# A change to a kernel

A Trainium2 kernel in Tile for eight cores. Each change is traced through the code before it is run; then its result is given, and at the end why.

## The inputs

From the reference program:

~~~python
kernel_name = 'mk_adj_preln_d4_adj_r2_9d6167'
~~~

The reference program's inputs, by name, type and shape, before any split over the cores:

~~~text
x: bfloat16 [4096, 128]
adj: bfloat16 [4096, 4096]
L0_gnn_t: bfloat16 [1]
L0_gnn_alpha: bfloat16 [1]
L0_gnn_W: bfloat16 [128, 128]
L0_gnn_b: bfloat16 [128]
L1_gnn_ff0_w: bfloat16 [2, 128, 128]
L1_gnn_ff1_w: bfloat16 [2, 128, 128]
L1_gnn_attn_w: bfloat16 [2, 256]
L1_gnn_g1: bfloat16 [128]
L1_gnn_b1: bfloat16 [128]
L1_gnn_g2: bfloat16 [128]
L1_gnn_b2: bfloat16 [128]
L2_gnn_cmt_weight: bfloat16 [4096]
L2_gnn_W: bfloat16 [128, 128]
L2_gnn_a: bfloat16 [256]
~~~

## The kernel

This version passes the check below. Parts that the changes do not touch are left out, as marked.

~~~python
import math
from concourse import mybir
import concourse.bass as bass
BF = mybir.dt.bfloat16
F32 = mybir.dt.float32
ALU = mybir.AluOpType
ACT = mybir.ActivationFunctionType
GROUPS = [list(range(8))]
PW = 134
NA = 3
ON_ACT = (0, 1, 4, 6, 8, 11, 13)
CLAMP = 25.0
# ... lines 13 to 16 left out
def kernel(tc, ins, outs):
    nc = tc.nc
    V, S, G, T = nc.vector, nc.scalar, nc.gpsimd, nc.tensor
# ... lines 20 to 27 left out
def network(tc, ins, outs, safe, flag):
    nc = tc.nc
    V, S, G, T = nc.vector, nc.scalar, nc.gpsimd, nc.tensor
    adj, x = ins["adj"], ins["x"]
    with tc.sbuf_pool(name="sb", bufs=1) as sb, tc.sbuf_pool(name="wk", bufs=2) as wk, \
            tc.psum_pool(name="pacc", bufs=1) as pacc, tc.psum_pool(name="pm", bufs=4) as pm:
        def bank(dt=F32, n=512):
            return pm.tile([128, n], dt, name="bank")
# ... lines 36 to 56 left out
        for c in range(8):
# ... lines 58 to 62 left out
            with nc.allow_non_contiguous_dma(reason="tiny vectors"):
                if c == 5:
                    late.append(nc.sync.dma_start(out=ff0[:], in_=ins["L1_gnn_ff0_w"][:, :, :].rearrange("k o f -> o k f")))
                    late.append(nc.sync.dma_start(out=aw[:], in_=ins["L1_gnn_attn_w"][:, :].rearrange("k (s c) -> c k s", s=2)))
                    for i, n in enumerate(["g1", "b1", "g2", "b2"]):
                        late.append(nc.sync.dma_start(out=gb[:, i:i + 1], in_=ins["L1_gnn_" + n][:].unsqueeze(1)))
                if c == 7:
                    late.append(nc.sync.dma_start(out=ff1[:], in_=ins["L1_gnn_ff1_w"][:, :, :].rearrange("k o f -> o k f")))
                    late.append(nc.sync.dma_start(out=w2[:], in_=ins["L2_gnn_W"][:, :]))
                    late.append(nc.sync.dma_start(out=a2[:], in_=ins["L2_gnn_a"][:].rearrange("(s c) -> c s", s=2)))
        warm = sb.tile([128, 128], BF, name="warm")
        V.memset(warm[:], 0.0)
        def warm_up(n, rhs=None):
            p = bank(F32, 128)
            for i in range(n):
                T.matmul(p[:], warm[:], warm[:] if rhs is None else rhs, start=True, stop=True)
        warm_up(34)
        ident = sb.tile([128, 128], BF, name="ident")
        V.memset(ident[:], 0.0)
        G.affine_select(out=ident[:], in_=ident[:], pattern=[[-1, 128]], compare_op=ALU.not_equal, fill=1.0, base=0, channel_multiplier=1)
        cst = sb.tile([128, 6], F32, name="cst")
        V.memset(cst[:, 0:1], 1e-5)
        V.memset(cst[:, 1:2], 16384 * 1e-10)
        V.memset(cst[:, 2:3], -1.0)
        V.memset(cst[:, 3:4], 4e-5)
        V.memset(cst[:, 4:5], -1.0 - math.log(2.0))
        V.memset(cst[:, 5:6], 16384 * 1e-5)
        eps, eps2, m1, eps4, melu, epsg = (cst[:, i:i + 1] for i in range(6))
        bad = sb.tile([128, 31], F32, name="bad")
        one_row = sb.tile([1, 128], BF, name="one_row")
        G.memset(one_row[:], 1.0)
        tiny_row = sb.tile([1, 129], BF, name="tiny_row")
        G.memset(tiny_row[:], 0.0)
        G.memset(tiny_row[:, 128:129], 1e-30)
        if safe:
            ident32 = sb.tile([128, 128], F32, name="ident32")
            V.tensor_copy(ident32[:], ident[:])
        def bc(t):
            return t.unsqueeze(2).broadcast_to((128, 4, 128))
        def stats(src, mv, q):
            st = wk.tile([128, 6], F32, name="st", bufs=4)
            V.bn_stats(st[:], src)
            V.bn_aggr(mv[:, q, :], st[:])
        def add_mean(out, a, b, sign, mean=None):
            t = wk.tile([128, 2], F32, name="rowsum", bufs=4)
            V.scalar_tensor_tensor(out=out, in0=a, scalar=1.0, in1=b, op0=ALU.mult, op1=ALU.add, accum_out=t[:, 0:1])
            mean = t[:, 1:2] if mean is None else mean
            V.tensor_scalar(out=mean, in0=t[:, 0:1], scalar1=sign / 128, scalar2=None, op0=ALU.mult)
            return mean
        def exchange(evs, emit):
            with tc.collective(replica_groups=GROUPS, shared_outs=[e[:] for e in evs], sems=len(evs)) as cc:
                incs = [cc.remote_dma_broadcast_einops(e[:], emit(i), remote_sem=cc.sems[i], repeat="R p f -> S p R f") for i, e in enumerate(evs)]
                for i, e in enumerate(evs):
                    cc.wait_inc(cc.sems[i], incs[i], acquire=[e[:]])
        def evset(name, w=PW, n=4):
            return [sb.tile([128, 8, w], BF, name=f"{name}{i}", tag=f"ev{w}_{i}", bufs=2 if w == PW else 1) for i in range(n)]
        def rsqrt(mvv, name, bias, scale=1.0):
            sd = wk.tile([128, 4], F32, name="sd")
            S.activation(out=sd[:], in_=mvv, func=ACT.Ln, bias=bias, scale=scale)
# ... lines 122 to 127 stand in the diff
        tmpw = sb.tile([128, 2, 128], F32, name="tmpw")
        C2 = sb.tile([128, 128], BF, name="C2")
        b1rep = sb.tile([128, 128], BF, name="b1rep")
        b2rep = sb.tile([128, 128], BF, name="b2rep")
        G.tensor_tensor(out=tmpw[:, 0, :], in0=ident[:], in1=ident[:, 127:128].broadcast_to((128, 128)), op=ALU.subtract)
        G.tensor_scalar(out=tmpw[:, 1, :], in0=ident[:], scalar1=1.0, scalar2=-1.0 / 128, op0=ALU.mult, op1=ALU.add)
        G.tensor_copy(C2[:], tmpw[:, 1, :])
        nident = sb.tile([128, 128], BF, name="nident")
        G.tensor_scalar(out=nident[:], in0=ident[:], scalar1=-1.0, scalar2=1.0, op0=ALU.mult, op1=ALU.add)
        G.tensor_copy(g32[:], gb[:])
        G.tensor_scalar(out=Lg[:], in0=tmpw[:, 0, :], scalar1=g32[:, 0:1], scalar2=1.0, op0=ALU.mult, op1=ALU.mult)
        G.tensor_copy(Lg[:, 127:128], gb[:, 1:2])
        G.tensor_scalar(out=Lc[:], in0=tmpw[:, 1, :], scalar1=g32[:, 0:1], scalar2=1.0, op0=ALU.mult, op1=ALU.mult)
        G.tensor_copy(b1rep[:], gb[:, 1:2].broadcast_to((128, 128)))
        G.tensor_copy(b2rep[:], gb[:, 3:4].broadcast_to((128, 128)))
# ... lines 143 to 177 left out
        ra = sb.tile([128, 2, 4], F32, name="ra")
        pay0 = sb.tile([128, 4, PW], BF, name="pay0")
        own0 = sb.tile([128, 4, PW], BF, name="own0")
        G.memset(pay0[:, :, 129:PW], 0.0)
        mv0 = sb.tile([128, 4, 2], F32, name="mv0")
        g0 = sb.tile([128, 4, 128], BF, name="g0")
        st0 = sb.tile([128, 4, 6], F32, name="st0")
        V.tensor_copy(al2[:, 0:1], al[:])
        for stage, q in [(0, 0), (0, 1), (1, 0), (0, 2), (1, 1), (2, 0), (0, 3), (1, 2), (2, 1), (1, 3), (2, 2), (2, 3)]:
            if stage == 0:
                V.bn_stats(st0[:, q, :], x_own[:, q, :])
            elif stage == 1:
                V.bn_aggr(mv0[:, q, :], st0[:, q, :])
            else:
                V.tensor_scalar(out=g0[:, q, :], in0=x_own[:, q, :], scalar1=mv0[:, q, 0:1], scalar2=0.0, op0=ALU.subtract, op1=ALU.max)
        rs0 = rsqrt(mv0[:, :, 1], "rs0", eps)
        V.tensor_scalar(out=ab[:, 0, :], in0=bb[:], scalar1=al2[:, 0:1], scalar2=None, op0=ALU.mult)
        V.tensor_copy(pay0[:, :, 128:129], al2[:, 0:1].unsqueeze(1).broadcast_to((128, 4, 1)))
        V.tensor_scalar(out=ra[:, 0, :], in0=rs0[:], scalar1=al2[:, 0:1], scalar2=None, op0=ALU.mult)
        ev0 = evset("ev0")
        pt = [bank(BF, 256) for _ in range(2)]
        for q in range(4):
            T.transpose(pt[q // 2][:, (q % 2) * 128:(q % 2) * 128 + 128], g0[:, q, :], ident[:])
        gT0 = sb.tile([128, 512], BF, name="gT0")
        V.tensor_copy(gT0[:, 0:256], pt[0][:])
        S.copy(gT0[:, 256:512], pt[1][:])
        l0_tr(0, (0,))
        pv0 = bank()
        for q in range(4):
            T.matmul(pv0[:, q * 128:(q + 1) * 128], gT0[:, q * 128:(q + 1) * 128], w0T[:], start=True, stop=True)
        def emit0(q):
            last = V.scalar_tensor_tensor(out=pay0[:, q, 0:128], in0=pv0[:, q * 128:(q + 1) * 128], scalar=ra[:, 0, q:q + 1], in1=ab[:, 0, :], op0=ALU.mult, op1=ALU.add)
# ... lines 210 to 215 left out
        V.tensor_scalar(out=al2[:, 1:2], in0=al2[:, 0:1], scalar1=-1.0, scalar2=1.0, op0=ALU.mult, op1=ALU.add)
        V.tensor_scalar(out=al1e[:], in0=al2[:, 1:2], scalar1=1e-30, scalar2=None, op0=ALU.add)
        V.tensor_scalar(out=ra[:, 1, :], in0=rs0[:], scalar1=al2[:, 1:2], scalar2=None, op0=ALU.mult)
        l0_tr(1)
        V.tensor_copy(own0[:, :, 128:129], al1e[:].unsqueeze(1).broadcast_to((128, 4, 1)))
        V.tensor_scalar(out=ab[:, 1, :], in0=bb[:], scalar1=al1e[:], scalar2=None, op0=ALU.mult)
        for q in range(4):
            V.scalar_tensor_tensor(out=own0[:, q, 0:128], in0=pv0[:, q * 128:(q + 1) * 128], scalar=ra[:, 1, q:q + 1], in1=ab[:, 1, :], op0=ALU.mult, op1=ALU.add)
# ... lines 224 to 227 left out
            t = sb.tile([128, 128], BF, name=name)
            S.copy(t[:], p[:])
            return t
        Wp, ff1c, br1 = [sb.tile([128, 129], BF, name=f"Wp{k}") for k in range(2)], [], []
        for k in range(2):
            G.tensor_copy(Wp[k][:, 128:129], ident[:, 127:128])
        wc = sb.tile([128, 4], BF, name="wc")
        gbias = sb.tile([128, 2], F32, name="gbias")
        gsum = sb.tile([128, 2], F32, name="gsum")
        Rall = sb.tile([128, 2, 130], BF, name="Rall")
        Rs = [Rall[:, k, :] for k in range(2)]
        W2 = sb.tile([128, 130], BF, name="W2")
        G.tensor_copy(W2[:, 0:128], w2[:])
        fTs, fgs = [], []
        w2T = sb.tile([128, 128], BF, name="w2T")
        def weights_scores():
            p = bank(BF, 256)
            for k in range(2):
                T.transpose(p[:, k * 128:(k + 1) * 128], ff0[:, k, :], ident[:])
            S.copy(Rall[:, :, 0:128], p[:].rearrange("p (k n) -> p k n", k=2))
            p2 = bank(F32, 4)
            for k in range(2):
                T.matmul(p2[:, 2 * k:2 * k + 2], ff0[:, k, :], aw[:, k, :], start=True, stop=True)
            V.tensor_copy(Rall[:, :, 128:130], p2[:].rearrange("p (k n) -> p k n", k=2))
            yield
            p4 = bank(F32, 8)
            for k in range(2):
                T.matmul(p4[:, 2 * k:2 * k + 2], Lc[:], Rs[k][:, 128:130], start=True, stop=True)
                T.matmul(p4[:, 4 + 2 * k:6 + 2 * k], b1rep[:], Rs[k][:, 128:130], start=True, stop=True)
            V.tensor_copy(wc[:].rearrange("p (n k) -> p k n", k=2), p4[:, 0:4].rearrange("p (k n) -> p k n", n=2))
            V.tensor_reduce(out=gsum[:], in_=p4[:, 4:8].rearrange("p (k n) -> p k n", n=2), axis=mybir.AxisListType.X, op=ALU.add)
        def weights_values(part):
            for k in range(2 if part == 0 else 0):
                p = bank(BF, 128)
                T.transpose(p[:], ff1[:, k, :], ident[:])
                t = sb.tile([128, 128], BF, name=f"ff1T{k}")
                S.copy(t[:], p[:])
                fTs.append(t)
                fg = sb.tile([128, 128], BF, name=f"fg{k}")
                S.activation(out=fg[:], in_=p[:], func=ACT.Copy, scale=g32[:, 2:3])
                fgs.append(fg)
            for k in range(2 if part == 0 else 0):
                p = bank(F32, 128)
                T.matmul(p[:], Lg[:], Rs[k][:, 0:128], start=True, stop=True)
                S.copy(Wp[k][:, 0:128], p[:])
            if part == 2:
                p = bank(BF, 128)
                T.transpose(p[:], w2[:], ident[:])
                S.copy(w2T[:], p[:])
            if part in (0, 2):
                return
            if part == 3:
                weights_tail(1)
                return
# ... lines 282 to 285 left out
        def weights_tail(k):
# ... lines 287 to 289 left out
            S.activation(out=br[:], in_=p[:], func=ACT.Copy, scale=0.5, bias=0.5)
# ... lines 291 to 339 left out
        mv1 = sb.tile([128, 4, 2], F32, name="mv1")
        g1 = sb.tile([128, 4, 128], BF, name="g1")
# ... lines 342 to 344 left out
        sg = sb.tile([128, 2, 4], F32, name="sg")
# ... lines 346 to 351 left out
        def x1_stage(stage, q):
            sl = slice(q * 128, (q + 1) * 128)
            if stage == 0:
                V.reciprocal(dinv[:, q:q + 1], o0[q][:, 128:129])
                t2s[q] = wk.tile([128, 128], F32, name="t2", bufs=4)
                S.activation(out=t2s[q][:], in_=o0[q][:, 0:128], func=ACT.Relu, scale=dinv[:, q:q + 1])
            elif stage == 1:
                rows[q] = wk.tile([128, 1], F32, name="rowsum", bufs=4)
                V.scalar_tensor_tensor(out=nx1[:, q, :], in0=t2s[q][:], scalar=-1.0, in1=x_own[:, q, :], op0=ALU.mult, op1=ALU.subtract, accum_out=rows[q][:])
            elif stage == 2:
                S.activation(out=g1[:, q, :], in_=nx1[:, q, :], func=ACT.Relu, scale=-128.0, bias=rows[q][:], accum_out=sg[:, 0, q:q + 1])
            elif stage == 3:
                V.bn_stats(st1[:, q, :], nx1[:, q, :])
            elif stage == 4:
                T.transpose(pts[q][:, sl], g1[:, q, :], ident[:])
                S.copy(gT1[:, sl], pts[q][:, sl])
            elif stage == 5:
                T.matmul(pd[:, 4 * q:4 * q + 4], gT1[:, sl], wc[:], start=True, stop=True)
            elif stage == 6:
                V.bn_aggr(mv1[:, q, :], st1[:, q, :])
            elif stage == 7:
                junk = wk.tile([128, 128], BF, name="junk")
                V.scalar_tensor_tensor(out=junk[:], in0=g1[:, q, :], scalar=1.0, in1=g1[:, q, :], op0=ALU.mult, op1=ALU.mult, accum_out=sg[:, 1, q:q + 1])
        x1_stage(0, 0)
        l0_mask(7, 2, 4)
        msave = sb.tile([128, 4, 128], BF, name="msave")
        mdiag = sb.tile([128, 4, 128], BF, name="mdiag")
        mown = maskP[:].rearrange("p a b -> p (a b)").rearrange("p (s x) -> p s x", s=4)[:, :, bass.ds(gpid * 512, 128)]
        G.tensor_scalar(out=msave[:], in0=mown, scalar1=-1.0, scalar2=1.0, op0=ALU.mult, op1=ALU.add)
        G.tensor_tensor(out=mdiag[:], in0=msave[:], in1=nident[:].unsqueeze(1).broadcast_to((128, 4, 128)), op=ALU.mult)
        G.tensor_scalar(out=mown, in0=mdiag[:], scalar1=-1.0, scalar2=1.0, op0=ALU.mult, op1=ALU.add)
        for stage, q in [(0, 1), (1, 0), (0, 2), (2, 0), (3, 0), (1, 1), (0, 3), (2, 1), (3, 1), (1, 2), (6, 0), (2, 2), (4, 0), (1, 3), (6, 1), (2, 3), (7, 0), (4, 1), (3, 2), (7, 1),
                         (5, 0), (4, 2), (5, 1), (3, 3), (6, 2), (4, 3), (7, 2), (5, 2), (5, 3), (6, 3)]:
            x1_stage(stage, q)
            if stage == 4:
                warm_up(7)
# ... lines 388 to 401 stand in the diff
        V.tensor_scalar(out=dsc[:], in0=ds[:], scalar1=CLAMP, scalar2=-CLAMP, op0=ALU.min, op1=ALU.max)
        pay1 = sb.tile([128, 2, 4, PW], BF, name="pay1")
        dv = ds[:, :, 2:4].rearrange("p q k -> p k q").unsqueeze(3)
        Fp = sb.tile([128, 4, 2], F32, name="Fp")
        Gc = sb.tile([128, 2, 4], BF, name="Gc")
        S.activation(out=Fp[:], in_=dsc[:, :, 2:4], func=ACT.Exp, scale=0.01)
        S.activation(out=Gc[:, 0, :], in_=dsc[:, :, 0], func=ACT.Exp, scale=0.99, bias=gbias[:, 0:1])
        rF = sb.tile([128, 4, 2], F32, name="rF")
        V.tensor_tensor(out=rF[:], in0=Fp[:], in1=r2[:].unsqueeze(2).broadcast_to((128, 4, 2)), op=ALU.mult)
        G.memset(pay1[:, :, :, 128:133], 0.0)
        G.tensor_copy(pay1[:, :, :, 129:130], dv)
        G.tensor_tensor(out=pay1[:, :, :, 130:131], in0=dv, in1=pay1[:, :, :, 129:130], op=ALU.subtract)
        S.activation(out=pay1[:, :, :, 133:134], in_=dsc[:, :, 2:4].rearrange("p q k -> p k q").unsqueeze(3), func=ACT.Exp, scale=0.99)
        S.activation(out=pay1[:, :, :, 127:128], in_=Fp[:].rearrange("p q k -> p k q").unsqueeze(3), func=ACT.Copy)
        S.activation(out=Gc[:, 1, :], in_=dsc[:, :, 1], func=ACT.Exp, scale=0.99, bias=gbias[:, 1:2])
        ev1 = [evset("ev1a"), evset("ev1b")]
        def emit1(i):
            k, q = i // 4, i % 4
            (V if k == 0 else G).tensor_scalar(out=pay1[:, k, q, 0:127], in0=g1[:, q, 0:127], scalar1=mg[:, q:q + 1], scalar2=rF[:, q, k:k + 1], op0=ALU.add, op1=ALU.mult)
            return pay1[:, k, q, :]
        exchange(ev1[0] + ev1[1], emit1)
        V.scalar_tensor_tensor(out=bad[:, 0:2], in0=gsum[:], scalar=0.99, in1=gbias[:], op0=ALU.mult, op1=ALU.not_equal)
        V.tensor_tensor(out=bad[:, 2:18], in0=ds[:].rearrange("p q n -> p (q n)"), in1=dsc[:].rearrange("p q n -> p (q n)"), op=ALU.not_equal)
        Gk = []
        for k in range(2):
            ps = bank()
            for q in range(4):
                T.matmul(ps[:, q * 128:(q + 1) * 128], Gc[:, k, q:q + 1].broadcast_to((128, 128)), ident[:], start=True, stop=True)
            g = sb.tile([128, 512], BF, name=f"G{k}")
            S.copy(g[:], ps[:])
            Gk.append(g)
        warm_up(10)
        rs1 = rsqrt(mv1[:, :, 1], "rs1", epsg, 16384.0)
        Cv = [t[:].rearrange("p s (c q) -> p s q c", q=4) for t in C]
        order.__exit__(None, None, None)
        h1 = sb.tile([128, 4, 128], BF, name="h1")
        x1m = xx[:, 1]
        G.tensor_scalar(out=x1m, in0=nx1, scalar1=-1.0, scalar2=-1.0, op0=ALU.mult, op1=ALU.add)
        if not safe:
            TPa = sb.tile([128, 32, 512], BF, name="TPa", tag="adjT")
            TPb = sb.tile([128, 32, 512], BF, name="TPb")
            slots = [t[:, 4 * i:4 * i + 4, :] for t in (TPa, TPb) for i in range(8)]
        def steps(H, ev, sl, mm, total):
            count = [0]
            def group_mask(i):
                return maskT[:, i * 4:i * 4 + 4, :]
            def col(i, j):
# ... lines 449 to 457 left out
            def part(e, x, n):
# ... lines 459 to 462 left out
            def scale(i):
                for j in range(4):
                    scale1(i, j)
            def relu1(i, j, pre):
                S.activation(out=sl[i][:, j, :], in_=sl[i][:, j, :] if pre else H[:], func=ACT.Relu, scale=col(i, j), bias=m1)
# ... lines 468 to 472 left out
            def dve(i):
                scale(i)
# ... lines 475 to 482 left out
            return {"pm": premask, "ts": scale, "dv": dve, "ra": lambda i: relu(i, True), "rb": lambda i: relu(i, False),
                    "gm": lambda i: mask(G, i), "gh": lambda x: part(G, 2 * x, 2), "mh": lambda x: part(V, 2 * x, 2), "g1": lambda x: part(G, x, 1), "m1": lambda x: part(V, x, 1),
                    "t1": lambda x: scale1(x // 4, x % 4), "p": lambda x: mult1(x // 4, x % 4, sl[x // 4]), "m": lambda x: mult1(x // 4, x % 4, group_mask(x // 4)),
                    "r1": lambda x: relu1(x // 4, x % 4, True), "ph": prehalf, "M": lambda i: mult(i, group_mask(i)), "P": lambda i: mult(i, sl[i])}
        def safe_tiles(s_col, gsum_col, ev, alpha):
            def rows(col, name):
                hl = wk.tile([128, 2, 4], BF, name="hl")
# ... lines 490 to 495 left out
                out = wk.tile([128, 512], F32, name=name, bufs=1)
                V.tensor_copy(out[:], pr[:])
                return out
            sf = wk.tile([128, 4], F32, name="sf")
            if gsum_col is None:
                V.tensor_copy(sf[:], s_col)
            else:
                V.tensor_scalar(out=sf[:], in0=s_col, scalar1=gsum_col, scalar2=None, op0=ALU.add)
            srow = rows(sf[:], "srow")
            dd = wk.tile([128, 2, 32], F32, name="dd")
            for s in range(4):
                V.tensor_tensor(out=dd[:, 0, s * 8:s * 8 + 8], in0=ev[s][:, :, 129], in1=ev[s][:, :, 130], op=ALU.add)
            V.tensor_scalar(out=dd[:, 1, :], in0=dd[:, 0, :], scalar1=CLAMP, scalar2=-CLAMP, op0=ALU.min, op1=ALU.max)
            V.tensor_scalar(out=dd[:, 1, :], in0=dd[:, 1, :], scalar1=-alpha, scalar2=None, op0=ALU.mult)
            def logits(t):
                e = wk.tile([128, 512], F32, name="sf_e")
                V.tensor_scalar(out=e[:], in0=srow[:], scalar1=dd[:, 0, t:t + 1], scalar2=None, op0=ALU.add)
                V.scalar_tensor_tensor(out=e[:], in0=e[:], scalar=alpha, in1=e[:], op0=ALU.mult, op1=ALU.max)
                V.tensor_tensor(out=e[:], in0=e[:], in1=maskT[:, t, :], op=ALU.mult)
                n = wk.tile([128, 512], F32, name="sf_n")
                V.tensor_scalar(out=n[:], in0=maskT[:, t, :], scalar1=NEG, scalar2=-NEG, op0=ALU.mult, op1=ALU.add)
                V.tensor_tensor(out=e[:], in0=e[:], in1=n[:], op=ALU.add)
                return e
            m = wk.tile([128, 512], F32, name="sf_m", bufs=1)
# ... lines 520 to 522 left out
            mx = wk.tile([128, 4], F32, name="sf_mx")
# ... lines 524 to 528 left out
            for t in range(32):
# ... lines 530 to 532 left out
                P = wk.tile([128, 512], BF, name="sf_P")
                S.activation(out=P[:], in_=e[:], func=ACT.Exp, bias=dd[:, 1, t:t + 1])
                yield P[:], ev[t // 8], t, t == 31
        def column_degrees(x):
            q = x // 2
            if x == 0:
                cdeg.append(o1[0][:, 0:4])
            for r in range(4 * (x % 2), 4 * (x % 2) + 4):
                for s in range(4):
                    T.matmul(cdeg[0][:, q:q + 1], Cv[r][:, s, q, :], ones[:], start=r == 0 and s == 0, stop=r == 7 and s == 3)
        def column_inverse():
            cz = sb.tile([128, 4], F32, name="cz")
            V.tensor_scalar(out=cz[:], in0=degree[:], scalar1=0.0, scalar2=None, op0=ALU.is_equal)
            V.tensor_tensor(out=ci[:], in0=degree[:], in1=cz[:], op=ALU.add)
# ... lines 547 to 555 left out
        x1y = sb.tile([128, 4, 128], F32, name="x1y")
        yys = sb.tile([128, 2, 4, 128], F32, name="yys", tag="ev4_0")
        gT2 = sb.tile([128, 512], BF, name="gT2")
        turns = [o1[2 + h][:].bitcast(BF) for h in range(2)]
        def l1_mm(k):
            def mm(tile, ev, t, first, last):
                T.matmul(o1[k][:], ev[:, t % 8, 0:128], tile, start=first, stop=last)
            return mm
        def post(k):
            ob = sb.tile([128, 512], BF, name=f"ob{k}")
            att = sb.tile([128, 4, 128], BF, name=f"att{k}")
            aT = sb.tile([128, 512], BF, name=f"aT{k}")
            rz = sb.tile([128, 4], F32, name=f"rz{k}")
            mva = sb.tile([128, 4, 2], F32, name=f"mva{k}")
            sta = sb.tile([128, 4, 6], F32, name=f"sta{k}")
            sda = sb.tile([128, 4], F32, name=f"sda{k}")
            ra1 = sb.tile([128, 4], F32, name=f"ra1_{k}")
            yy = yys[:, k]
            P = {}
            def part(name, q):
                if (name, q // 2) not in P:
                    P[name, q // 2] = bank(F32, 258)
                return P[name, q // 2][:, (q % 2) * 129:(q % 2) * 129 + 129]
            def sl(q):
                return slice(q * 128, (q + 1) * 128)
            def values(q):
                S.copy(ob[:, sl(q)], o1[k][:, sl(q)])
                T.matmul(part("pp", q), ob[:, sl(q)], Wp[k][:], start=True, stop=True)
            def residual(q):
                pq = part("pp", q)
                V.scalar_tensor_tensor(out=att[:, q, :], in0=pq[:, 0:128], scalar=rz[:, q:q + 1], in1=h1[:, q, :], op0=ALU.mult, op1=ALU.add)
            def recip(q):
                V.reciprocal(rz[:, q:q + 1], part("pp", q)[:, 128:129])
            def bn(q):
                V.bn_stats(sta[:, q, :], att[:, q, :])
            def aggr(q):
                V.bn_aggr(mva[:, q, :], sta[:, q, :])
            def turn(q):
                if k == 0 and q >= 2:
                    P["t", q] = bank(BF, 512)[:]
                else:
                    P["t", q] = turns[q % 2]
                T.transpose(P["t", q][:, sl(q)], att[:, q, :], ident[:])
            def turned(q):
                S.copy(aT[:, sl(q)], P["t", q][:, sl(q)])
                T.matmul(part("pf", q)[:, 0:128], aT[:, sl(q)], ff1c[k][:], start=True, stop=True)
            def variance(q):
                h = slice(q, q + 2)
                S.activation(out=sda[:, h], in_=mva[:, h, 1], func=ACT.Ln, bias=eps4, scale=4.0)
                S.activation(out=ra1[:, h], in_=sda[:, h], func=ACT.Exp, scale=-0.5)
            def elu(q):
                V.scalar_tensor_tensor(out=yy[:, q, :], in0=part("pf", q)[:, 0:128], scalar=ra1[:, q:q + 1], in1=br1[k][:], op0=ALU.mult, op1=ALU.add)
                e = wk.tile([128, 128], F32, name="e", bufs=4)
                S.activation(out=e[:], in_=yy[:, q, :], func=ACT.Exp, bias=melu, scale=2.0)
                P["e", q] = e
            def elu2(q):
                V.scalar_tensor_tensor(out=yy[:, q, :], in0=P["e", q][:], scalar=0.5, in1=yy[:, q, :], op0=ALU.min, op1=ALU.max)
            def add(q):
                if k == 0:
                    G.tensor_tensor(out=x1y[:, q, :], in0=yy[:, q, :], in1=x1m[:, q, :], op=ALU.add)
                else:
                    V.scalar_tensor_tensor(out=nx2[:, q, :], in0=yy[:, q, :], scalar=-1.0, in1=x1y[:, q, :], op0=ALU.mult, op1=ALU.subtract, accum_out=sum2[:, q:q + 1])
            def gate(q):
                S.activation(out=g2[:, q, :], in_=nx2[:, q, :], func=ACT.Relu, scale=-128.0, bias=sum2[:, q:q + 1])
            return {"val": values, "res": residual, "turn": turn, "turned": turned, "var": variance, "elu": elu, "elu2": elu2, "add": add, "rz": recip, "bn": bn, "ag": aggr, "gt": gate}
        def h1_all(_):
            for q in range(4):
                V.tensor_scalar(out=h1[:, q, :], in0=g1[:, q, :], scalar1=rs1[:, q:q + 1], scalar2=None, op0=ALU.mult)
        pv = []
        def l2_square(q):
            if q == 0:
                V.scalar_tensor_tensor(out=ns2[:], in0=sum2[:], scalar=-1.0, in1=sum2[:], op0=ALU.mult, op1=ALU.mult)
                junk = wk.tile([128, 128], BF, name="junk")
                S.activation(out=junk[:], in_=nx2[:, q, :], func=ACT.Square, scale=128.0 ** 0.5, accum_out=sq2[:, q:q + 1])
            else:
                junk = wk.tile([128, 128], BF, name="junkv")
# ... lines 632 to 638 stand in the diff
            T.transpose(turns[q // 2][:, q * 128:(q + 1) * 128], g2[:, q, :], ident[:])
        def l2_turned(q):
            sl = slice(q * 128, (q + 1) * 128)
            (V.tensor_copy if q < 2 else S.copy)(gT2[:, sl], turns[q // 2][:, sl])
# ... lines 643 to 648 stand in the diff
        def run(program, table):
            for item in program.split():
# ... lines 651 to 658 stand in the diff
        if safe:
            weights_values(0)
            weights_values(2)
            weights_values(1)
            weights_values(3)
            h1_all(0)
            for k in range(2):
                for tile, ev, t, last in safe_tiles(ds[:, :, k], gsum[:, k:k + 1], ev1[k], 0.01):
                    l1_mm(k)(tile, ev, t, t == 0, last)
                if k == 0:
                    for n in ("val", "rz", "res", "bn", "ag"):
                        for q in range(4):
                            post0[n](q)
                    for q in range(4):
                        post0["turn"](q)
                        post0["turned"](q)
                    post0["var"](0)
                    post0["var"](2)
            run(tail, [post0, post(1)])
        else:
            order = tc.manual_schedule(engines={mybir.EngineType.DVE, mybir.EngineType.Activation, mybir.EngineType.PE, mybir.EngineType.Pool})
# ... lines 680 to 689 stand in the diff
        G.tensor_scalar(out=mown, in0=msave[:], scalar1=-1.0, scalar2=1.0, op0=ALU.mult, op1=ALU.add)
# ... lines 691 to 697 stand in the diff
                            in1=rs2[:, 2 * hq:2 * hq + 2].unsqueeze(2).broadcast_to((128, 2, 2)), op=ALU.mult)
        dsc2 = sb.tile([128, 4, 2], F32, name="dsc2")
        V.tensor_scalar(out=dsc2[:], in0=ds2[:], scalar1=CLAMP, scalar2=-CLAMP, op0=ALU.min, op1=ALU.max)
        pay2 = sb.tile([128, 4, PW], BF, name="pay2")
        G.memset(pay2[:, :, 131:133], 0.0)
        G.tensor_copy(pay2[:, :, 129:130], ds2[:, :, 1:2])
        G.tensor_tensor(out=pay2[:, :, 130:131], in0=ds2[:, :, 1:2], in1=pay2[:, :, 129:130], op=ALU.subtract)
        Fp2 = sb.tile([128, 4], F32, name="Fp2")
        S.activation(out=Fp2[:], in_=dsc2[:, :, 1], func=ACT.Exp, scale=0.2)
        rF2 = sb.tile([128, 4], F32, name="rF2")
        V.tensor_tensor(out=rF2[:], in0=Fp2[:], in1=rs2[:], op=ALU.mult)
        Gc2 = sb.tile([128, 4], BF, name="Gc2")
        S.activation(out=Gc2[:], in_=dsc2[:, :, 0], func=ACT.Exp, scale=0.8)
        S.activation(out=pay2[:, :, 133:134], in_=dsc2[:, :, 1:2], func=ACT.Exp, scale=0.8)
        S.activation(out=pay2[:, :, 128:129], in_=Fp2[:].unsqueeze(2), func=ACT.Copy)
# ... lines 713 to 718 stand in the diff
            return pay2[:, q, :]
        exchange(ev2, emit2)
        G2 = sb.tile([128, 512], BF, name="G2")
        S.copy(G2[:], ps[:])
        order.__exit__(None, None, None)
        def l2_init(_):
            V.tensor_copy(degree[:], cdeg[0])
            o2.extend(acc4())
            for q in range(4):
                T.matmul(o2[q][:, 0:129], one_row[:], tiny_row[:], start=True, stop=False)
        common["in"] = l2_init
        def l2_mm(tile, ev, t, first, last):
            for q in range(4):
                T.matmul(o2[q][:, 0:129], tile[:, q * 128:(q + 1) * 128], ev[:, t % 8, 0:129], start=False, stop=last)
        pay3 = sb.tile([128, 4, PW], BF, name="pay3")
        G.memset(pay3[:, :, 128:PW], 0.0)
# ... lines 735 to 742 stand in the diff
                l2_mm(tile, ev, t, False, last)
        else:
            run("wu:0:6 pm:0:2 in:0:0 ts:0:1 gm:0:1 rb:0:0 M:0:0 gh:0:0 gh:0:1 pm:0:4 M:0:2 ra:0:2 dv:0:3 M:0:4 m:0:24 m:0:25 ph:0:12 P:0:3 P:0:1 ra:0:4 dv:0:5 P:0:2 p:0:0 p:0:1 r1:0:24 r1:0:25 P:0:5 P:0:4 "
                "t1:0:26 t1:0:27 mh:0:13 ts:0:7 mh:0:14 mh:0:15 p:0:24 p:0:2 p:0:3 p:0:26 p:0:27 p:0:25 p:0:28 p:0:29 p:0:30 p:0:31", [steps(G2, ev2, slots[0:8], l2_mm, 46)])
        V.tensor_tensor(out=bad[:, 18:26], in0=ds2[:].rearrange("p q n -> p (q n)"), in1=dsc2[:].rearrange("p q n -> p (q n)"), op=ALU.not_equal)
        column_inverse()
        x3 = sb.tile([128, 4, 128], F32, name="x3")
        mv3 = sb.tile([128, 4, 2], F32, name="mv3")
        g3 = sb.tile([128, 4, 128], BF, name="g3")
        rz2 = sb.tile([128, 4], F32, name="rz2")
        rl = sb.tile([128, 4, 128], F32, name="rl")
        st3 = sb.tile([128, 4, 6], F32, name="st3")
        sd3 = sb.tile([128, 4], F32, name="sd3")
        rs3 = sb.tile([128, 4], F32, name="rs3")
        warm_up(28)
        def l3_stage(stage, q):
            if stage == 0:
                V.reciprocal(rz2[:, q:q + 1], o2[q][:, 128:129])
                S.activation(out=rl[:, q, :], in_=o2[q][:, 0:128], func=ACT.Relu, scale=rz2[:, q:q + 1])
            elif stage == 1:
                V.tensor_tensor(out=x3[:, q, :], in0=rl[:, q, :], in1=nx2[:, q, :], op=ALU.subtract)
            elif stage == 2:
                V.bn_stats(st3[:, q, :], x3[:, q, :])
            elif stage == 3:
                V.bn_aggr(mv3[:, q, :], st3[:, q, :])
            elif stage == 4:
                h = slice(q, q + (2 if q == 2 else 1))
                S.activation(out=sd3[:, h], in_=mv3[:, h, 1], func=ACT.Ln, bias=eps)
                S.activation(out=rs3[:, h], in_=sd3[:, h], func=ACT.Exp, scale=-0.5)
            elif stage == 5:
                V.tensor_scalar(out=g3[:, q, :], in0=x3[:, q, :], scalar1=mv3[:, q, 0:1], scalar2=0.0, op0=ALU.subtract, op1=ALU.max)
            elif stage == 6:
                S.activation(out=pay3[:, q, 0:128], in_=g3[:, q, :], func=ACT.Copy, scale=rs3[:, q:q + 1])
        for stage, q in [(0, 0), (0, 1), (0, 2), (0, 3), (1, 0), (1, 1), (2, 0), (3, 0), (4, 0), (2, 1), (5, 0), (3, 1), (6, 0), (4, 1), (1, 2), (5, 1), (6, 1), (1, 3),
                         (2, 2), (2, 3), (3, 2), (3, 3), (4, 2), (5, 2), (5, 3), (6, 2), (6, 3)]:
            l3_stage(stage, q)
            if (stage, q) == (5, 0):
                warm_up(12, g3[:, 0, :])
        V.tensor_scalar(out=bad[:, 26:30], in0=rz2[:], scalar1=1e20, scalar2=None, op0=ALU.is_gt)
        V.tensor_reduce(out=bad[:, 30:31], in_=bad[:, 0:30], axis=mybir.AxisListType.X, op=ALU.max)
        V.tensor_copy(pay3[:, 3, 129:130], bad[:, 30:31])
        exchange(ev3, lambda q: pay3[:, q, :])
        o3 = acc4()
# ... lines 786 to 792 left out
        def emit4(q):
            V.scalar_tensor_tensor(out=pay4[:, q, :], in0=o3[q][:, 0:128], scalar=ci[:, q:q + 1], in1=x3[:, q, :], op0=ALU.mult, op1=ALU.add)
# ... lines 795 to 807 left out
        if not safe:
            badc = wk.tile([128, 1], BF, name="badc")
# ... lines 810 to 813 left out
~~~

## The check

Each version is built for the chip and then run in the instruction-level simulator with its race detector on. The run must end, and the outputs must be finite and agree with the reference within bounds. A version can fail by a data race, a semaphore race, a deadlock, NaN or inf, wrong values, a read of memory that it has not written, or a refusal by the build. The simulator fills memory that was never written with NaN and refuses most reads of bytes that still belong to an earlier tile. Tile gives a tile its slot at its first write; tiles of one tag take their slots in the order in which the code first writes them, while other ready work may be reordered; a deadlock over slots is found when the kernel is built.

## Change 1, to the kernel above

~~~diff
--- before.py
+++ after.py
@@ -122,6 +122,8 @@
             rs = sb.tile([128, 4], F32, name=name)
             S.activation(out=rs[:], in_=sd[:], func=ACT.Exp, scale=-0.5)
             return rs
+        mhalf = sb.tile([128, 4], F32, name="mhalf")
+        G.memset(mhalf[:], -0.5)
         g32 = sb.tile([128, 4], F32, name="g32")
         Lg = sb.tile([128, 128], BF, name="Lg")
         Lc = sb.tile([128, 128], BF, name="Lc")
@@ -388,14 +390,17 @@
         warm_up(26)
         wv = wk.tile([128, 4], F32, name="wv")
         mg2 = wk.tile([128, 4], F32, name="mg2")
+        mg3 = wk.tile([128, 4], F32, name="mg3")
         V.scalar_tensor_tensor(out=mg2[:], in0=sg[:, 0, :], scalar=-1.0 / 16384, in1=sg[:, 0, :], op0=ALU.mult, op1=ALU.mult)
-        V.scalar_tensor_tensor(out=mg2[:], in0=mv1[:, :, 1], scalar=16384 * 1e-5, in1=mg2[:], op0=ALU.mult, op1=ALU.add)
+        V.tensor_scalar(out=mg3[:], in0=mv1[:, :, 1], scalar1=16384 * 1e-5, scalar2=16384 * 1e-10, op0=ALU.mult, op1=ALU.add)
+        V.tensor_tensor(out=mg2[:], in0=mg3[:], in1=mg2[:], op=ALU.add)
         x1_stage(7, 3)
         V.scalar_tensor_tensor(out=wv[:], in0=sg[:, 1, :], scalar=1.0 / 128, in1=mg2[:], op0=ALU.mult, op1=ALU.add)
         V.tensor_scalar(out=mg[:], in0=sg[:, 0, :], scalar1=-1.0 / 128, scalar2=None, op0=ALU.mult)
         V.tensor_scalar(out=gbias[:], in0=gsum[:], scalar1=CLAMP, scalar2=-CLAMP, op0=ALU.min, op1=ALU.max)
         V.tensor_scalar(out=gbias[:], in0=gbias[:], scalar1=0.99, scalar2=None, op0=ALU.mult)
-        r2 = rsqrt(wv[:], "r2", eps2)
+        r2 = sb.tile([128, 4], F32, name="r2")
+        G.tensor_tensor(out=r2[:], in0=wv[:], in1=mhalf[:], op=ALU.pow)
         ds = sb.tile([128, 4, 4], F32, name="ds")
         V.tensor_tensor(out=ds[:], in0=pdv[:, :, 0:4], in1=r2[:].unsqueeze(2).broadcast_to((128, 4, 4)), op=ALU.mult)
         dsc = sb.tile([128, 4, 4], F32, name="dsc")
@@ -632,7 +637,8 @@
                 V.scalar_tensor_tensor(out=junk[:], in0=nx2[:, q, :], scalar=128.0, in1=nx2[:, q, :], op0=ALU.mult, op1=ALU.mult, accum_out=sq2[:, q:q + 1])
         def l2_var(_):
             V.tensor_tensor(out=vr2[:], in0=sq2[:], in1=ns2[:], op=ALU.add)
-            V.tensor_scalar(out=vr2[:], in0=vr2[:], scalar1=0.0, scalar2=None, op0=ALU.max)
+            V.tensor_scalar(out=vr2[:], in0=vr2[:], scalar1=0.0, scalar2=16384 * 1e-5, op0=ALU.max, op1=ALU.add)
+            G.tensor_tensor(out=rs2[:], in0=vr2[:], in1=mhalf[:], op=ALU.pow)
         def l2_turn(q):
             if not pv:
                 pv.extend([None] + [bank(F32, 260) for _ in range(2)])
@@ -643,6 +649,7 @@
             T.matmul(pv[1 + q // 2][:, (q % 2) * 130:(q % 2) * 130 + 130], gT2[:, sl], W2[:], start=True, stop=True)
         sq2 = sb.tile([128, 4], F32, name="sq2")
         ns2 = sb.tile([128, 4], F32, name="ns2")
+        rs2 = sb.tile([128, 4], F32, name="rs2")
         vr2 = sb.tile([128, 4], F32, name="vr2")
         sum2 = sb.tile([128, 4], F32, name="sum2")
         common = {"h1": h1_all, "wv": weights_values, "cd": column_degrees, "wu": lambda n: warm_up(n), "sx": l2_square, "vx": l2_var, "t2": l2_turn, "u2": l2_turned}
@@ -651,8 +658,8 @@
                 name, k, i = item.split(":")
                 (common[name] if name in common else table[int(k)][name])(int(i))
         tail = ("elu:0:0 elu:0:1 elu2:0:0 elu:0:2 elu2:0:1 elu:0:3 elu2:0:2 elu2:0:3 add:0:0 add:0:1 add:0:2 add:0:3 "
-                "val:1:0 val:1:1 val:1:2 val:1:3 wu:0:8 rz:1:0 rz:1:1 res:1:0 res:1:1 turn:1:0 turn:1:1 wu:0:5 rz:1:2 rz:1:3 bn:1:0 bn:1:1 res:1:2 res:1:3 ag:1:0 ag:1:1 "
-                "turned:1:0 turned:1:1 turn:1:2 turn:1:3 wu:0:4 bn:1:2 bn:1:3 var:1:0 ag:1:2 ag:1:3 turned:1:2 turned:1:3 var:1:2 wu:0:18 cd:0:0 cd:0:1 elu:1:0 elu:1:1 "
+                "val:1:0 val:1:1 val:1:2 val:1:3 wu:0:8 rz:1:0 rz:1:1 res:1:0 res:1:1 turn:1:0 turn:1:1 wu:0:5 bn:1:0 bn:1:1 rz:1:2 rz:1:3 ag:1:0 ag:1:1 res:1:2 res:1:3 "
+                "turned:1:0 turned:1:1 var:1:0 turn:1:2 turn:1:3 wu:0:4 bn:1:2 bn:1:3 ag:1:2 ag:1:3 turned:1:2 turned:1:3 var:1:2 wu:0:18 cd:0:0 cd:0:1 elu:1:0 elu:1:1 "
                 "elu:1:2 elu:1:3 elu2:1:0 elu2:1:1 add:1:0 add:1:1 gt:1:0 gt:1:1 t2:0:0 t2:0:1 elu2:1:2 elu2:1:3 add:1:2 add:1:3 gt:1:2 gt:1:3 t2:0:2 t2:0:3 "
                 "u2:0:0 u2:0:1 sx:0:0 u2:0:2 u2:0:3 sx:0:1 sx:0:2 sx:0:3 vx:0:0 cd:0:2 cd:0:3 cd:0:4")
         post0 = post(0)
@@ -680,10 +687,10 @@
             order.__enter__()
             table = [{**steps(Gk[k], ev1[k], slots[8 * k:8 * k + 8], l1_mm(k), 4 * (11 if k == 0 else 12)), **(post0 if k == 0 else {})} for k in range(2)]
             run("pm:0:2 ts:0:1 gm:0:1 rb:0:0 M:0:0 gm:0:0 pm:0:4 M:0:2 ra:0:2 M:0:4 M:1:0 M:1:2 dv:0:5 P:0:5 ra:0:4 wv:0:0 ts:0:3 P:0:1 gm:0:3 P:0:2 pm:1:0 dv:0:6 "
-                "P:0:4 P:0:6 ra:1:0 wv:0:2 dv:0:7 P:0:0 ts:1:1 gm:1:1 pm:1:2 P:0:7 rb:1:5 gm:1:5 M:1:5 ra:1:2 P:0:3 dv:1:3 h1:0:0 pm:1:4 M:1:4 P:1:0 P:1:3 "
-                "val:0:0 val:0:1 val:0:2 val:0:3 P:1:1 wv:0:1 ts:1:6 gh:1:12 g1:1:26 rz:0:0 rz:0:1 res:0:0 res:0:1 rz:0:2 rz:0:3 res:0:2 res:0:3 P:1:2 wv:0:3 ra:1:4 "
-                "bn:0:0 bn:0:1 bn:0:2 bn:0:3 ag:0:0 ag:0:1 ag:0:2 ag:0:3 turn:0:0 turn:0:1 turn:0:2 turn:0:3 ts:1:7 mh:1:14 mh:1:15 m1:1:27 P:1:5 p:1:16 p:1:17 p:1:18 "
-                "turned:0:0 turned:0:1 turned:0:2 turned:0:3 p:1:19 p:1:28 p:1:29 p:1:30 p:1:31 p:1:24 p:1:25 p:1:27 p:1:26 var:0:0 var:0:2", table)
+                "P:0:4 P:0:6 ra:1:0 wv:0:2 dv:0:7 P:0:0 ts:1:1 gm:1:1 pm:1:2 P:0:7 rb:1:5 wv:0:1 gm:1:5 M:1:5 ra:1:2 P:0:3 dv:1:3 h1:0:0 pm:1:4 M:1:4 P:1:0 P:1:3 p:1:4 p:1:5 "
+                "val:0:0 val:0:1 val:0:2 val:0:3 p:1:6 p:1:7 ts:1:6 ts:1:7 gh:1:12 g1:1:26 mh:1:14 rz:0:0 rz:0:1 res:0:0 res:0:1 rz:0:2 rz:0:3 res:0:2 res:0:3 P:1:2 ra:1:4 p:1:16 wv:0:3 "
+                "bn:0:0 bn:0:1 bn:0:2 bn:0:3 ag:0:0 ag:0:1 ag:0:2 ag:0:3 turn:0:0 turn:0:1 turn:0:2 turn:0:3 mh:1:15 m1:1:27 p:1:17 p:1:18 p:1:19 P:1:5 p:1:28 p:1:29 "
+                "turned:0:0 turned:0:1 turned:0:2 turned:0:3 var:0:0 var:0:2 p:1:30 p:1:31 p:1:27 p:1:24 p:1:25 p:1:26", table)
             table[1].update(post(1))
             run(tail, table)
             order.__exit__(None, None, None)
@@ -691,7 +698,6 @@
         o2 = []
         order = tc.manual_schedule(engines={mybir.EngineType.DVE, mybir.EngineType.Activation, mybir.EngineType.PE})
         order.__enter__()
-        rs2 = rsqrt(vr2[:], "rs2", epsg)
         ds2 = sb.tile([128, 4, 2], F32, name="ds2")
         for hq in range(2):
             V.tensor_tensor(out=ds2[:, 2 * hq:2 * hq + 2, :], in0=pv[1 + hq][:].rearrange("p (q n) -> p q n", n=130)[:, :, 128:130],
@@ -713,6 +719,8 @@
         ps = bank()
         for q in range(4):
             T.matmul(ps[:, q * 128:(q + 1) * 128], Gc2[:, q:q + 1].broadcast_to((128, 128)), ident[:], start=True, stop=True)
+        for x in (5, 6, 7):
+            column_degrees(x)
         ev2 = evset("ev2")
         def emit2(q):
             V.tensor_scalar(out=pay2[:, q, 0:128], in0=pv[1 + q // 2][:, (q % 2) * 130:(q % 2) * 130 + 128], scalar1=rF2[:, q:q + 1], scalar2=None, op0=ALU.mult)
@@ -735,8 +743,6 @@
         ev3 = evset("ev3")
         order = tc.manual_schedule(engines={mybir.EngineType.DVE, mybir.EngineType.Activation, mybir.EngineType.PE, mybir.EngineType.Pool})
         order.__enter__()
-        for x in (5, 6, 7):
-            column_degrees(x)
         if safe:
             l2_init(0)
             for tile, ev, t, last in safe_tiles(ds2[:, :, 0], None, ev2, 0.2):
~~~

### Trace

1. Hunks in order.
 - Hunk 1: new `mhalf` [128,4] F32 in `sb`, filled with -0.5 on Pool.
 - Hunk 2: new `mg3` in `wk`. The variance sum takes the constant `16384 * 1e-10`, and `r2` becomes a Pool `pow` of `wv` by `mhalf` in place of the Ln/Exp pair.
 - Hunk 3: `l2_var` adds `16384 * 1e-5` and writes `rs2` with a Pool `pow`.
 - Hunk 4: declares `rs2` [128,4] F32.
 - Hunk 5: `tail` moves `rz:1:2 rz:1:3`, `res:1:2 res:1:3`, `bn`, `ag` and `var:1:0`.
 - Hunk 6: the layer-1 program moves `wv:0:1`, `wv:0:3`, `ts:1:7`, `mh`, `p` and `var` items. It touches `o1`, the `bank` tag and `slots`.
 - Hunk 7: removes the old `rs2`.
 - Hunks 8 and 9: `column_degrees` 5, 6, 7 move ahead of `exchange(ev2, emit2)`.

2. `mhalf`: does a writer precede every read? `G.memset(mhalf[:], -0.5)` covers all four columns before either `pow`. Both readers are Pool instructions, and the Trainium skill's GPSIMD page warns that program order does not order the Q7 cores across partitions. Here each core reads its own partitions, and Tile also records the dependency.

3. `r2` arithmetic. Before: exp(-0.5·ln(wv + eps2)), with eps2 = 16384e-10 and wv = sg1/128 - sg0²/16384 + 16384e-5·var. After: `mg3` = 16384e-5·var + 16384e-10, then `mg2` = mg3 + (-sg0²/16384), then wv adds sg1/128. The constant enters once and the sum is the same.
 - Could `pow` see a negative base where Ln did not? Both forms take the same quantity up to rounding, so a negative value would already have been NaN under Ln. With g1 on a 128× scale, the variance term dominates the rounding.

4. `r2` operands. `wv`, `mhalf` and `r2` are all [128,4] F32 in SBUF, so the rule that GpSimd cannot touch PSUM is met. Whether Pool's `tensor_tensor` accepts `ALU.pow` is not stated by the Trainium skill; it describes elementwise work there as software in fp32. This remains an open risk of refusal with no line against it.
 - The later readers `V.tensor_tensor(... in1=r2[:]...)` for `ds` and `rF` use the same name. `r2` is allocated from `sb`, as `rsqrt` did.

5. `l2_var`: old `rs2` = (max(vr2,0) + epsg)^-0.5 with scale 1. New: `op0=ALU.max, op1=ALU.add` with 16384e-5, then `pow`. The base is at least 0.16384, so NaN is excluded for finite input.
 - Is `rs2` bound when the closure runs? `rs2 = sb.tile(...)` stands before `run` is called, and `vx:0:0` in `tail` writes all four columns. Readers `ds2` and `rF2` come later. The safe path also runs `tail`, so `rs2` is written there too.

6. Layer-1 coverage, k=0: M on groups 0, 2, 4 gives 12. P runs groups 5,1,2,4,6,0,7,3, giving 32. The sum 44 matches 4*11.
 - k=1: M on 0, 2, 5, 4 gives 16. P: group 0 and group 3, tiles 4-7, group 2 (8-11), 16, 17-19, group 5 (20-23), 28-31, 27, 24-26. That is 32 distinct tiles, and 48 = 4*12. Nothing is dropped or doubled, so start and stop fall on the true first and last matmul.

7. Readiness of each moved multiply.
 - `p:1:4`-`p:1:7` need `ts:1:1 gm:1:1`, both earlier.
 - `p:1:16` follows `pm:1:4` and `ra:1:4`; tiles 17-19 also follow.
 - `p:1:28 p:1:29` follow `ts:1:7` and `mh:1:14` (part(V,28,2)). `p:1:30 p:1:31` follow `mh:1:15`.
 - `p:1:24 p:1:25` follow `gh:1:12`, 26 follows `g1:1:26`, and 27 follows `m1:1:27`. `ts:1:6` is ahead of `gh`.
 - `val:0:0` reads `o1[0]` after `P:0:3`, the last k=0 product. All of these hold.

8. Weights: does the new spot of `wv:0:1` or `wv:0:3` read something unmade? `fTs`, `fgs` and `Wp` come from `wv:0:0`, and `w2T` from `wv:0:2`; both are earlier. The order 0, 2, 1, 3 equals the safe path's order. Lines 282-285 are left out. `turned:0:0` uses `ff1c[0]` after both calls, and `turned:1:0` uses `ff1c[1]` in `tail`.

9. `bank` slots (4), by first write: pp0, pp1 at `val:0`; the `wv:0:3` tile or tiles; then t2, t3 from `turn:0:2/3`; then pf0, pf1.
 - Can `turn` block? pp0 and pp1 are last read by `rz`/`res` on DVE, all four earlier in the program. The weights tile is evacuated within its own item. Then t2, t3, pf0 and pf1 make exactly four. In `tail`, `elu:0` reads pf0 and pf1 before `wu:0:8` needs a slot.
 - Every wait points backward in the listed order, so the manual schedule holds no cycle.

10. `tail` k=1: `bn:1:0` follows `res:1:0`. `rz:1:2` precedes `res:1:2`, which precedes `turn:1:2` and `bn:1:2`. `var:1:0` reads `mva[:, 0:2, 1]` after `ag:1:0 ag:1:1`, and `var:1:2` follows `ag:1:3`. `turn:1:2` goes to columns 256-383 of `turns[0]`, apart from q=0's, and Tile orders same-bank accesses. In the layer-1 program, `var:0:0 var:0:2` follow all `ag:0` items.

11. `column_degrees`: x=4 in `tail` runs q=2, r 0-3. x=5 continues r 4-7 with no start. x=6 starts q=3 at r=0, s=0; x=7 ends it.
 - Does that start harm column 2? The PSUM page says first_mm clears bits and not data, and column 2 is finished by x=5.
 - The bank is `o1[0]`. It is still live, since `V.tensor_copy(degree[:], cdeg[0])` in `l2_init` reads it before `o2.extend(acc4())` takes new tiles. `Cv[r]` for every r has been read by x=0-3, so it is written. The move remains outside the `safe` branch, so both paths run it.

12. Space: added are `mhalf` and `mg3`, 16 bytes per buffer before padding; the total cannot be formed from the printed lines.

13. Weighing: no printed line yields a race, an unwritten read, a lost tile or a slot cycle. The riskiest new access is the Pool `pow` writing `rs2` for `ds2`; its value is closed by the 0.16384 floor and its order by Tile's dependencies. The leftover doubt is acceptance of `pow` on Pool. The forecast is that the version passes.

Verdict before the run: it passes the check (chance of passing: 82 in 100).

### Result

The version passed the check.

## Why change 1 passed

A near version was refused by the build:

~~~text
AssertionError: tensor_scalar on nc.gpsimd: op0=add and op1=pow must each be one of bypass, add, subtract, mult, max, min, is_equal, is_gt, is_ge, is_le, is_lt, the Pool engine's TENSOR_SCALAR op set (neuron-cc: NCC_IXCG966 "Instruction engine check failed (Pool)"; a bit-vector op pair is a Vector-engine-only form there, NCC_IBIR766). not_equal and the bit-vector ops run on nc.vector.tensor_scalar; divide, pow, mod and abs_max on neither engine's tensor_scalar
~~~

From that version to this one (the hunks that bear on the fault; 9 others are left out):

~~~diff
--- before.py
+++ after.py
@@ -115,11 +117,12 @@
         def evset(name, w=PW, n=4):
             return [sb.tile([128, 8, w], BF, name=f"{name}{i}", tag=f"ev{w}_{i}", bufs=2 if w == PW else 1) for i in range(n)]
-        def rsqrt(out, in_, bias, op=ALU.add):
-            G.tensor_scalar(out=out, in0=in_, scalar1=bias, scalar2=-0.5, op0=op, op1=ALU.pow)
-        def rsqrt_act(out, in_, bias, scale):
+        def rsqrt(mvv, name, bias, scale=1.0):
             sd = wk.tile([128, 4], F32, name="sd")
-            sd = sd[:, 0:in_.shape[1]]
-            S.activation(out=sd, in_=in_, func=ACT.Ln, bias=bias, scale=scale)
-            S.activation(out=out, in_=sd, func=ACT.Exp, scale=-0.5)
+            S.activation(out=sd[:], in_=mvv, func=ACT.Ln, bias=bias, scale=scale)
+            rs = sb.tile([128, 4], F32, name=name)
+            S.activation(out=rs[:], in_=sd[:], func=ACT.Exp, scale=-0.5)
+            return rs
+        mhalf = sb.tile([128, 4], F32, name="mhalf")
+        G.memset(mhalf[:], -0.5)
         g32 = sb.tile([128, 4], F32, name="g32")
         Lg = sb.tile([128, 128], BF, name="Lg")
@@ -190,6 +193,5 @@
             else:
                 V.tensor_scalar(out=g0[:, q, :], in0=x_own[:, q, :], scalar1=mv0[:, q, 0:1], scalar2=0.0, op0=ALU.subtract, op1=ALU.max)
-        rs0 = sb.tile([128, 4], F32, name="rs0")
-        rsqrt(rs0[:], mv0[:, :, 1], 1e-5)
+        rs0 = rsqrt(mv0[:, :, 1], "rs0", eps)
         V.tensor_scalar(out=ab[:, 0, :], in0=bb[:], scalar1=al2[:, 0:1], scalar2=None, op0=ALU.mult)
         V.tensor_copy(pay0[:, :, 128:129], al2[:, 0:1].unsqueeze(1).broadcast_to((128, 4, 1)))
@@ -396,11 +395,11 @@
         V.tensor_scalar(out=mg3[:], in0=mv1[:, :, 1], scalar1=16384 * 1e-5, scalar2=16384 * 1e-10, op0=ALU.mult, op1=ALU.add)
         V.tensor_tensor(out=mg2[:], in0=mg3[:], in1=mg2[:], op=ALU.add)
+        x1_stage(7, 3)
+        V.scalar_tensor_tensor(out=wv[:], in0=sg[:, 1, :], scalar=1.0 / 128, in1=mg2[:], op0=ALU.mult, op1=ALU.add)
         V.tensor_scalar(out=mg[:], in0=sg[:, 0, :], scalar1=-1.0 / 128, scalar2=None, op0=ALU.mult)
         V.tensor_scalar(out=gbias[:], in0=gsum[:], scalar1=CLAMP, scalar2=-CLAMP, op0=ALU.min, op1=ALU.max)
         V.tensor_scalar(out=gbias[:], in0=gbias[:], scalar1=0.99, scalar2=None, op0=ALU.mult)
-        x1_stage(7, 3)
-        V.scalar_tensor_tensor(out=wv[:], in0=sg[:, 1, :], scalar=1.0 / 128, in1=mg2[:], op0=ALU.mult, op1=ALU.add)
         r2 = sb.tile([128, 4], F32, name="r2")
-        rsqrt(r2[:], wv[:], 16384 * 1e-10, ALU.max)
+        G.tensor_tensor(out=r2[:], in0=wv[:], in1=mhalf[:], op=ALU.pow)
         ds = sb.tile([128, 4, 4], F32, name="ds")
         V.tensor_tensor(out=ds[:], in0=pdv[:, :, 0:4], in1=r2[:].unsqueeze(2).broadcast_to((128, 4, 4)), op=ALU.mult)
@@ -608,8 +607,6 @@
             def variance(q):
                 h = slice(q, q + 2)
-                if k == 0:
-                    rsqrt_act(ra1[:, h], mva[:, h, 1], eps, 1.0)
-                else:
-                    rsqrt(ra1[:, h], mva[:, h, 1], 1e-5)
+                S.activation(out=sda[:, h], in_=mva[:, h, 1], func=ACT.Ln, bias=eps4, scale=4.0)
+                S.activation(out=ra1[:, h], in_=sda[:, h], func=ACT.Exp, scale=-0.5)
             def elu(q):
                 V.scalar_tensor_tensor(out=yy[:, q, :], in0=part("pf", q)[:, 0:128], scalar=ra1[:, q:q + 1], in1=br1[k][:], op0=ALU.mult, op1=ALU.add)
@@ -642,5 +638,6 @@
         def l2_var(_):
             V.tensor_tensor(out=vr2[:], in0=sq2[:], in1=ns2[:], op=ALU.add)
-            rsqrt(rs2[:], vr2[:], 16384 * 1e-5, ALU.max)
+            V.tensor_scalar(out=vr2[:], in0=vr2[:], scalar1=0.0, scalar2=16384 * 1e-5, op0=ALU.max, op1=ALU.add)
+            G.tensor_tensor(out=rs2[:], in0=vr2[:], in1=mhalf[:], op=ALU.pow)
         def l2_turn(q):
             if not pv:
@@ -776,5 +774,6 @@
             elif stage == 4:
                 h = slice(q, q + (2 if q == 2 else 1))
-                rsqrt(rs3[:, h], mv3[:, h, 1], 1e-5)
+                S.activation(out=sd3[:, h], in_=mv3[:, h, 1], func=ACT.Ln, bias=eps)
+                S.activation(out=rs3[:, h], in_=sd3[:, h], func=ACT.Exp, scale=-0.5)
             elif stage == 5:
                 V.tensor_scalar(out=g3[:, q, :], in0=x3[:, q, :], scalar1=mv3[:, q, 0:1], scalar2=0.0, op0=ALU.subtract, op1=ALU.max)
~~~

The place most likely to break was `op=ALU.pow` on Pool, in two new instructions: `G.tensor_tensor(out=r2[:], in0=wv[:], in1=mhalf[:], op=ALU.pow)` and the same form writing `rs2` in `l2_var`.

The near version put the power in `G.tensor_scalar(out=out, in0=in_, scalar1=bias, scalar2=-0.5, op0=op, op1=ALU.pow)`. The build refused it because Pool's tensor_scalar op set has no `pow`; the message adds that `pow` is on neither engine's tensor_scalar. The message's `op0=add` is the helper's default. The first printed call with it is the one for `rs0`, so that is likely the refused one. The `r2` and `rs2` calls used `ALU.max`, but their `op1=ALU.pow` breaks the same rule.

Here the -0.5 is a tensor, filled by `G.memset(mhalf[:], -0.5)`, and the power is a two-tensor op on SBUF operands, which this build accepted. The other square roots are Ln and Exp activations on ScalarE. The deciding rule comes from the message.

The values hold too. `wv` gains the 16384e-10 once, through `mg3`, and `vr2` is floored at 0 and then raised by 0.16384 before `pow`.

On a chip. No chip run of this version is shown, and a pass in the simulator leaves that open.

The trace in hindsight. The forecast was right. Steps 3 and 5 decide the values, and steps 6 and 7 the reordered program: 12+32=44 and 16+32=48 both recount, and each moved product follows its scale and mask. Step 4 named the real risk, `ALU.pow` on Pool's `tensor_tensor`, but left it "an open risk of refusal"; the pass settles it for this build, and the near version's message refuses the tensor_scalar form and says nothing of tensor_tensor. Step 13 then ranked the `rs2` write by value and order, closing a lesser risk than legality. Step 8 rests partly on the left-out body of `weights_values`, and steps 7, 9 and 11 partly on left-out definitions of the table entries, the other `bank` users and `acc4`.

To carry over. When a change moves an inverse square root onto Pool, check the operation against the exact instruction form: here `pow` was refused in Pool's tensor_scalar and accepted in its tensor_tensor with a constant exponent tile.
